# Rebalancing the second decoder's skip addition across Vector and GpSimd, and the order and engine split of the strip phase's value copies

A Trainium2 kernel in raw Bass, reviewed for correctness before it was run.

## The reference

~~~python
import numpy as np
import jax
import jax.numpy as jnp
def _softmax(x, axis=-1):
    return jax.nn.softmax(x, axis=axis)
def _gelu(x):
    return jax.nn.gelu(x, approximate=True)
def _silu(x):
    return jax.nn.silu(x)
def _sigmoid(x):
    return jax.nn.sigmoid(x)
def _layernorm(x, axis=-1, eps=1e-05):
    m = jnp.mean(x, axis=axis, keepdims=True)
    v = jnp.var(x, axis=axis, keepdims=True)
    return (x - m) / jnp.sqrt(v + eps)
def _scatter_add(tgt, idx, src, axis=0):
    return tgt.at[idx].add(src)
def _segment_sum(src, seg, n):
    return jax.ops.segment_sum(src, seg, n)
kernel_name = 'mk_conv_preact_d2_conv_nchw128_r2_6216d5'
def setup_inputs(seed: int=0):
    np.random.seed(seed)
    _w = jnp.asarray
    def _rec_inputs():
        import jax
        import jax.numpy as jnp
        _gk = jax.random.key(seed)
        x = -0.0003929 + 0.9999 * jax.random.normal(jax.random.fold_in(_gk, 1), (2, 64, 128, 128), jnp.float32)
        return x
    x = _rec_inputs()
    def _L0_conv_setup():
        import jax, jax.numpy as jnp
        import numpy as np
        from jax import lax
        BN_EPS = 0.001
        BN_S = float(1.0 / np.sqrt(1.0 + BN_EPS))
        DN = ('NCHW', 'OIHW', 'NCHW')
        def conv3(x, w, stride):
            return lax.conv_general_dilated(x, w, (stride, stride), [(1, 1), (1, 1)], dimension_numbers=DN)
        def conv1x1(x, w, stride):
            return lax.conv_general_dilated(x, w, (stride, stride), [(0, 0), (0, 0)], dimension_numbers=DN)
        def deconv2(x, w):
            n, c, h, wd = x.shape
            y = jnp.einsum('nchw,cokl->nohkwl', x, w)
            return y.reshape(n, w.shape[1], 2 * h, 2 * wd)
        def basic_block(x, w1, w2, stride=1, ds=None):
            out = jax.nn.relu(conv3(x, w1, stride) * BN_S)
            out = conv3(out, w2, 1) * BN_S
            identity = conv1x1(x, ds, stride) * BN_S if ds is not None else x
            return jax.nn.relu(out + identity)
        key = jax.random.key(seed)
        ks = jax.random.split(key, 18)
        D = 64
        w33 = lambda k: jax.random.normal(k, (D, D, 3, 3), jnp.float32) * 0.04
        w11 = lambda k: jax.random.normal(k, (D, D, 1, 1), jnp.float32) * 0.12
        wT = lambda k: jax.random.normal(k, (D, D, 2, 2), jnp.float32) * 0.06
        return {'x': jax.random.normal(ks[0], (2, D, 128, 128), jnp.float32), 'e0b0c1': w33(ks[1]), 'e0b0c2': w33(ks[2]), 'e0b1c1': w33(ks[3]), 'e0b1c2': w33(ks[4]), 'e1b0c1': w33(ks[5]), 'e1b0c2': w33(ks[6]), 'e1b0ds': w11(ks[7]), 'e1b1c1': w33(ks[8]), 'e1b1c2': w33(ks[9]), 'e2b0c1': w33(ks[10]), 'e2b0c2': w33(ks[11]), 'e2b0ds': w11(ks[12]), 'e2b1c1': w33(ks[13]), 'e2b1c2': w33(ks[14]), 'dec0w': wT(ks[15]), 'dec1w': wT(ks[16])}
    _L0_conv_all = _L0_conv_setup()
    _L0_conv_in = {k: v for k, v in _L0_conv_all.items() if k in ('e0b0c1', 'e0b0c2', 'e0b1c1', 'e0b1c2', 'e1b0c1', 'e1b0c2', 'e1b0ds', 'e1b1c1', 'e1b1c2', 'e2b0c1', 'e2b0c2', 'e2b0ds', 'e2b1c1', 'e2b1c2', 'dec0w', 'dec1w')}
    del _L0_conv_all
    def _L1_conv_setup():
        import jax, jax.numpy as jnp
        import numpy as np
        K = 3
        PAD = 1
        STRIDE = 1
        def _conv2d(x, w, b, stride, pad):
            y = jax.lax.conv_general_dilated(x, w, window_strides=(stride, stride), padding=[(pad, pad), (pad, pad)], dimension_numbers=('NCHW', 'OIHW', 'NCHW'))
            return y + b[None, :, None, None]
        def _deform_conv(x, offsets, w_def, stride, pad):
            B, C, H, W = x.shape
            Cout = w_def.shape[0]
            Ho, Wo = (offsets.shape[2], offsets.shape[3])
            K2 = K * K
            off = offsets.reshape(B, K2, 2, Ho, Wo)
            dy, dx = (off[:, :, 0], off[:, :, 1])
            k = jnp.arange(K2)
            iy = (k // K).astype(x.dtype)
            ix = (k % K).astype(x.dtype)
            hs = (jnp.arange(Ho) * stride - pad).astype(x.dtype)
            ws = (jnp.arange(Wo) * stride - pad).astype(x.dtype)
            py = hs[None, None, :, None] + iy[None, :, None, None] + dy
            px = ws[None, None, None, :] + ix[None, :, None, None] + dx
            y0 = jnp.floor(py)
            x0 = jnp.floor(px)
            wy = py - y0
            wx = px - x0
            x_flat = x.reshape(B, C, H * W)
            def gather(yi, xi, wgt):
                valid = (yi >= 0) & (yi < H) & (xi >= 0) & (xi < W)
                yic = jnp.clip(yi, 0, H - 1).astype(jnp.int32)
                xic = jnp.clip(xi, 0, W - 1).astype(jnp.int32)
                idx = (yic * W + xic).reshape(B, -1)
                g = jax.vmap(lambda xf, i: xf[:, i])(x_flat, idx)
                return g * (wgt * valid).reshape(B, 1, -1)
            val = gather(y0, x0, (1 - wy) * (1 - wx))
            val = val + gather(y0, x0 + 1, (1 - wy) * wx)
            val = val + gather(y0 + 1, x0, wy * (1 - wx))
            val = val + gather(y0 + 1, x0 + 1, wy * wx)
            val = val.reshape(B, C, K2, Ho, Wo)
            return jnp.einsum('bckhw,ock->bohw', val, w_def.reshape(Cout, C, K2))
        key = jax.random.key(seed)
        k1, k2, k3, k4 = jax.random.split(key, 4)
        B, C, H, W, Cout = (8, 64, 32, 32, 64)
        x = jax.random.normal(k1, (B, C, H, W), dtype=jnp.float32)
        w_off = jax.random.normal(k2, (2 * K * K, C, K, K), dtype=jnp.float32) * 0.01
        b_off = jax.random.normal(k3, (2 * K * K,), dtype=jnp.float32) * 0.01
        w_def = jax.random.normal(k4, (Cout, C, K, K), dtype=jnp.float32) * (1.0 / np.sqrt(C * K * K))
        return {'x': x, 'w_off': w_off, 'b_off': b_off, 'w_def': w_def}
    _L1_conv_all = _L1_conv_setup()
    _L1_conv_in = {k: v for k, v in _L1_conv_all.items() if k in ('w_off', 'b_off', 'w_def')}
    del _L1_conv_all
    return {'x': x, 'L0_conv_e0b0c1': _L0_conv_in['e0b0c1'], 'L0_conv_e0b0c2': _L0_conv_in['e0b0c2'], 'L0_conv_e0b1c1': _L0_conv_in['e0b1c1'], 'L0_conv_e0b1c2': _L0_conv_in['e0b1c2'], 'L0_conv_e1b0c1': _L0_conv_in['e1b0c1'], 'L0_conv_e1b0c2': _L0_conv_in['e1b0c2'], 'L0_conv_e1b0ds': _L0_conv_in['e1b0ds'], 'L0_conv_e1b1c1': _L0_conv_in['e1b1c1'], 'L0_conv_e1b1c2': _L0_conv_in['e1b1c2'], 'L0_conv_e2b0c1': _L0_conv_in['e2b0c1'], 'L0_conv_e2b0c2': _L0_conv_in['e2b0c2'], 'L0_conv_e2b0ds': _L0_conv_in['e2b0ds'], 'L0_conv_e2b1c1': _L0_conv_in['e2b1c1'], 'L0_conv_e2b1c2': _L0_conv_in['e2b1c2'], 'L0_conv_dec0w': _L0_conv_in['dec0w'], 'L0_conv_dec1w': _L0_conv_in['dec1w'], 'L1_conv_w_off': _L1_conv_in['w_off'], 'L1_conv_b_off': _L1_conv_in['b_off'], 'L1_conv_w_def': _L1_conv_in['w_def']}
def reference(x, L0_conv_e0b0c1, L0_conv_e0b0c2, L0_conv_e0b1c1, L0_conv_e0b1c2, L0_conv_e1b0c1, L0_conv_e1b0c2, L0_conv_e1b0ds, L0_conv_e1b1c1, L0_conv_e1b1c2, L0_conv_e2b0c1, L0_conv_e2b0c2, L0_conv_e2b0ds, L0_conv_e2b1c1, L0_conv_e2b1c2, L0_conv_dec0w, L0_conv_dec1w, L1_conv_w_off, L1_conv_b_off, L1_conv_w_def):
    import jax
    import jax.numpy as jnp
    def _L0_conv_ref(x, e0b0c1, e0b0c2, e0b1c1, e0b1c2, e1b0c1, e1b0c2, e1b0ds, e1b1c1, e1b1c2, e2b0c1, e2b0c2, e2b0ds, e2b1c1, e2b1c2, dec0w, dec1w):
        import jax, jax.numpy as jnp
        import numpy as np
        from jax import lax
        BN_EPS = 0.001
        BN_S = float(1.0 / np.sqrt(1.0 + BN_EPS))
        DN = ('NCHW', 'OIHW', 'NCHW')
        def conv3(x, w, stride):
            return lax.conv_general_dilated(x, w, (stride, stride), [(1, 1), (1, 1)], dimension_numbers=DN)
        def conv1x1(x, w, stride):
            return lax.conv_general_dilated(x, w, (stride, stride), [(0, 0), (0, 0)], dimension_numbers=DN)
        def deconv2(x, w):
            n, c, h, wd = x.shape
            y = jnp.einsum('nchw,cokl->nohkwl', x, w)
            return y.reshape(n, w.shape[1], 2 * h, 2 * wd)
        def basic_block(x, w1, w2, stride=1, ds=None):
            out = jax.nn.relu(conv3(x, w1, stride) * BN_S)
            out = conv3(out, w2, 1) * BN_S
            identity = conv1x1(x, ds, stride) * BN_S if ds is not None else x
            return jax.nn.relu(out + identity)
        x = basic_block(x, e0b0c1, e0b0c2)
        x = basic_block(x, e0b1c1, e0b1c2)
        f0 = x
        x = basic_block(x, e1b0c1, e1b0c2, stride=2, ds=e1b0ds)
        x = basic_block(x, e1b1c1, e1b1c2)
        f1 = x
        x = basic_block(x, e2b0c1, e2b0c2, stride=2, ds=e2b0ds)
        x = basic_block(x, e2b1c1, e2b1c2)
        x = (jax.nn.relu(deconv2(x, dec0w) * BN_S) + f1) * BN_S
        x = (jax.nn.relu(deconv2(x, dec1w) * BN_S) + f0) * BN_S
        return x
    def _L1_conv_ref(x, w_off, b_off, w_def):
        import jax, jax.numpy as jnp
        import numpy as np
        K = 3
        PAD = 1
        STRIDE = 1
        def _conv2d(x, w, b, stride, pad):
            y = jax.lax.conv_general_dilated(x, w, window_strides=(stride, stride), padding=[(pad, pad), (pad, pad)], dimension_numbers=('NCHW', 'OIHW', 'NCHW'))
            return y + b[None, :, None, None]
        def _deform_conv(x, offsets, w_def, stride, pad):
            B, C, H, W = x.shape
            Cout = w_def.shape[0]
            Ho, Wo = (offsets.shape[2], offsets.shape[3])
            K2 = K * K
            off = offsets.reshape(B, K2, 2, Ho, Wo)
            dy, dx = (off[:, :, 0], off[:, :, 1])
            k = jnp.arange(K2)
            iy = (k // K).astype(x.dtype)
            ix = (k % K).astype(x.dtype)
            hs = (jnp.arange(Ho) * stride - pad).astype(x.dtype)
            ws = (jnp.arange(Wo) * stride - pad).astype(x.dtype)
            py = hs[None, None, :, None] + iy[None, :, None, None] + dy
            px = ws[None, None, None, :] + ix[None, :, None, None] + dx
            y0 = jnp.floor(py)
            x0 = jnp.floor(px)
            wy = py - y0
            wx = px - x0
            x_flat = x.reshape(B, C, H * W)
            def gather(yi, xi, wgt):
                valid = (yi >= 0) & (yi < H) & (xi >= 0) & (xi < W)
                yic = jnp.clip(yi, 0, H - 1).astype(jnp.int32)
                xic = jnp.clip(xi, 0, W - 1).astype(jnp.int32)
                idx = (yic * W + xic).reshape(B, -1)
                g = jax.vmap(lambda xf, i: xf[:, i])(x_flat, idx)
                return g * (wgt * valid).reshape(B, 1, -1)
            val = gather(y0, x0, (1 - wy) * (1 - wx))
            val = val + gather(y0, x0 + 1, (1 - wy) * wx)
            val = val + gather(y0 + 1, x0, wy * (1 - wx))
            val = val + gather(y0 + 1, x0 + 1, wy * wx)
            val = val.reshape(B, C, K2, Ho, Wo)
            return jnp.einsum('bckhw,ock->bohw', val, w_def.reshape(Cout, C, K2))
        offsets = _conv2d(x, w_off, b_off, STRIDE, PAD)
        return _deform_conv(x, offsets, w_def, STRIDE, PAD)
    def _gn(v, G=32, eps=1e-05):
        B_, C_, H_, W_ = v.shape
        g = v.reshape(B_, G, C_ // G, H_, W_)
        m = jnp.mean(g, axis=(2, 3, 4), keepdims=True)
        s = jnp.var(g, axis=(2, 3, 4), keepdims=True)
        return ((g - m) / jnp.sqrt(s + eps)).reshape(v.shape)
    def _ln_c(v, eps=1e-06):
        m = jnp.mean(v, axis=1, keepdims=True)
        s = jnp.var(v, axis=1, keepdims=True)
        return (v - m) / jnp.sqrt(s + eps)
    def _ln_t(v, eps=1e-05):
        m = jnp.mean(v, axis=-1, keepdims=True)
        s = jnp.var(v, axis=-1, keepdims=True)
        return (v - m) / jnp.sqrt(s + eps)
    def _to_tokens(v):
        B_, C_, H_, W_ = v.shape
        return v.reshape(B_, C_, H_ * W_).transpose(0, 2, 1)
    def _from_tokens(t, like):
        B_, C_, H_, W_ = like.shape
        return t.transpose(0, 2, 1).reshape(B_, C_, H_, W_)
    x = x + _L0_conv_ref(_gn(x), L0_conv_e0b0c1, L0_conv_e0b0c2, L0_conv_e0b1c1, L0_conv_e0b1c2, L0_conv_e1b0c1, L0_conv_e1b0c2, L0_conv_e1b0ds, L0_conv_e1b1c1, L0_conv_e1b1c2, L0_conv_e2b0c1, L0_conv_e2b0c2, L0_conv_e2b0ds, L0_conv_e2b1c1, L0_conv_e2b1c2, L0_conv_dec0w, L0_conv_dec1w)
    x = x + _L1_conv_ref(_gn(x), L1_conv_w_off, L1_conv_b_off, L1_conv_w_def)
    return x
_drawn_inputs = setup_inputs
def setup_inputs(seed=0):
    import zlib
    import numpy as np
    out = dict(_drawn_inputs(seed))
    spreads = {}
    factors = {'L0_conv_e2b0c1': 2.736,
     'L0_conv_e2b0c2': 2.732,
     'L0_conv_e2b1c1': 3.601,
     'L0_conv_e2b1c2': 3.054,
     'L1_conv_b_off': 7.295}
    for name, (base, spread) in spreads.items():
        noise = np.random.default_rng([zlib.crc32(name.encode()), seed]).standard_normal(out[name].shape)
        drawn = base * np.exp(spread * noise) if base else spread * noise
        out[name] = jnp.asarray(drawn.astype(out[name].dtype))
    for name, factor in factors.items():
        out[name] = (out[name] * factor).astype(out[name].dtype)
    return out
~~~

## The kernel before

This version passed the check below.

Parts that the change does not touch are left out, as marked.

~~~python
from contextlib import ExitStack
import numpy as np
import concourse.bass as bass
from concourse import mybir
F32 = mybir.dt.float32
BF16 = mybir.dt.bfloat16
I32 = mybir.dt.int32
ACT = mybir.ActivationFunctionType
ALU = mybir.AluOpType
AX = mybir.AxisListType
P = 128
BN_S = float(1.0 / np.sqrt(1.0 + 0.001))
IMAGES, CH, H0, W0 = 2, 64, 128, 128
BANK = 512
RING = 4
GN_EPS = 1e-5
CROSS = 3
K = 3
TAPS = K * K
PS = 4
REACH = 2
HALO = REACH + 1
WIN = PS + 2 * HALO
WPX = WIN * WIN
PHASES = PS
LEAD = 4
QUADS = W0 // PHASES + 2
WIN_GROUPS = [(max(PHASES * q - (LEAD - HALO), 0), min(PHASES * (q + 1) - (LEAD - HALO), WIN)) for q in range(3)]
PADH = H0 + 2 * HALO
STRIPS = H0 // PS
PATCHES = W0 // PS
OFFC = 2 * TAPS
PARTS = 3
BC_K = PARTS * OFFC + 3
ODD_AT = 32
CONV1 = ["e0b0c1", "e0b0c2", "e0b1c1", "e0b1c2", "e1b0c2", "e1b1c1", "e1b1c2", "e2b0c2", "e2b1c1", "e2b1c2"]
CONV2 = ["e1b0c1", "e2b0c1"]
UNITS = IMAGES * TAPS
DIST_RING = 6
POOL_UNITS = [n for n in range(UNITS) if n % 6 != 5]
DVE_UNITS = [n for n in range(UNITS) if n % 6 == 5]
GROUP = 3
GROUPS = -(-PATCHES // GROUP)
FIRST_GROUP_AT = UNITS - GROUPS
TAP_PAIRS = -(-TAPS // 2)
FIRST_WEIGHED_AT = FIRST_GROUP_AT - TAP_PAIRS
ACT_GROUPS = [1, 3, 5, 7, 10]
DVE_GROUPS = [g for g in range(GROUPS) if g not in ACT_GROUPS]
SUM_BANK = 6
VAL_BANKS = (4, 5, 7)
YSTEP = 8
CHUNKS = H0 // YSTEP
TILES8 = H0 // 8
class Level:
    def __init__(self, side):
        self.side = side
        self.pairs = side // 2
        self.pitch = side + 2
        self.rows = BANK // side
        self.tiles = self.pairs // self.rows
FULL, HALF, QUART = Level(H0), Level(H0 // 2), Level(H0 // 4)
LAYERS = [("e0b0c1", 16), ("e0b0c2", 16), ("e0b1c1", 16), ("e0b1c2", 16), ("e1b0c1", 4), ("e1b0c2", 4), ("e1b1c1", 4),
          ("e1b1c2", 4), ("e2b0c1", 1), ("e2b0c2", 1), ("e2b1c1", 1), ("e2b1c2", 1), ("dec0", 4), ("dec1", 16), ("off", 8)]
PE_AT, PE_TILES = {}, 0
for _n, _t in LAYERS:
    PE_AT[_n] = PE_TILES
    PE_TILES += _t
DVE_AT, DVE_TILES = {}, 0
for _n, _t in [("norm1", 17), ("e0b0c2", 16), ("e0b1c2", 16), ("e1b1c2", 4), ("e2b1c2", 1), ("dec0", 4), ("dec1", 16),
               ("norm2", 17)]:
    DVE_AT[_n] = DVE_TILES
    DVE_TILES += _t
ACT_AT, ACT_TILES = {}, 0
for _n, _t in [("e0b0c1", 16), ("e0b1c1", 16), ("e1b0c1", 4), ("e1b0c2", 4), ("e1b1c1", 4), ("e2b0c1", 1), ("e2b0c2", 1),
               ("e2b1c1", 1), ("dec0", 4), ("dec1", 16), ("off", 8)]:
    ACT_AT[_n] = ACT_TILES
    ACT_TILES += _t
def loop(eng, start, end):
    if end - start == 1:
        yield start
# ... lines 81 to 83 left out
def build(nc, x, w1, w2, wds, wdec, woff, boff, wdef, wtaps, gmat, ident, sel, rampc, selg, places, out):
    es = ExitStack()
    with es:
        E = es.enter_context
# ... lines 88 to 103 left out
        LIMIT = nc.sbuf_usable_end
        base = (nc.sbuf_base + 31) // 32 * 32
        arena = E(nc.sbuf_tensor("arena", [P, (LIMIT - base) // 4 - 8], F32))
# ... lines 107 to 110 left out
        maps_start = m.at
        xm, xc = m("xm", [P, 64, 130]), m("xc", [P, 66, 130])
        t_start = m.at
        tm, tc = m("tm", [P, 64, 130]), m("tc", [P, 66, 130])
# ... lines 115 to 127 left out
        turn = Map(m.at)
        tmp = m("tmp", [P, 4, BANK])
        turned = turn("turned", [P, 2, 2, BANK])
        off32 = split("off32", [P, 2, BANK])
# ... lines 132 to 163 left out
        g_x1 = m3("g_x1", [CH, BANK])
        g_out = m3("g_out", [CH, BANK])
        X, T = (FULL, xm, xc), (FULL, tm, tc)
        HX, HT = (HALF, hxm, hxc), (HALF, htm, htc)
        QX, QT = (QUART, qxm, qxc), (QUART, qtm, qtc)
        psum = E(nc.psum_tensor("psum", [P, 8, BANK], F32))
        TURN_BANK, STAT_BANK = RING, RING + 2
        def sem(name):
            return E(nc.semaphore(name))
        w_first = sem("w_first")
        w_in = sem("w_in")
        c_in = sem("c_in")
        x_in = [sem(f"x_in{q}") for q in range(4)]
        raw_in = [sem(f"raw_in{q}") for q in range(2)]
        x1_out = sem("x1_out")
        pe_tiles = sem("pe_tiles")
        act_tiles = sem("act_tiles")
        dve_tiles = sem("dve_tiles")
        dve_step = sem("dve_step")
        stat_cols = sem("stat_cols")
        stat_sum = sem("stat_sum")
        var_ready = sem("var_ready")
        root_ready = sem("root_ready")
        cross_made = sem("cross_made")
        stats_in = sem("stats_in")
        rows_free = sem("rows_free")
        freed = sem("freed")
        raw_added = sem("raw_added")
        final_rows = sem("final_rows")
        borders = sem("borders")
        turn_done = sem("turn_done")
        turn_taken = sem("turn_taken")
        pm_out = [sem(f"pm_out{i}") for i in range(2)]
        off_ready = sem("off_ready")
        pool_step = sem("pool_step")
        off_split = sem("off_split")
        parts_out = [sem(f"parts_out{i}") for i in range(2)]
        sel_in = sem("sel_in")
        offs_in = [sem(f"offs_in{i}") for i in range(2)]
        win_in = [sem(f"win_in{i}") for i in range(2)]
        x1_in = [sem(f"x1_in{i}") for i in range(2)]
        dist_made = sem("dist_made")
        dist_abs = sem("dist_abs")
        hats_made = sem("hats_made")
        prod_pool = sem("prod_pool")
        prod_dve = sem("prod_dve")
        vals_made = sem("vals_made")
        vals_dve = sem("vals_dve")
        vals_act = sem("vals_act")
        strip_conv = sem("strip_conv")
        strip_sum = sem("strip_sum")
        out_done = [sem(f"out_done{i}") for i in range(2)]
        excess_done = sem("excess_done")
        carried = sem("carried")
        zeros_set = sem("zeros_set")
# ... lines 219 to 235 left out
        MARGIN_SEMS = [x1_out, *pm_out, *out_done, g_stored, *parts_out]
        MARGIN, ONE = 16, 1
        ONE_SEMS = [final_rows, raw_added, g_hats, g_conv, g_sampled, g_abs, g_sum, g_taken]
        x1d = nc.dram_tensor("x1d", [IMAGES, CH, H0, W0], F32, kind="Internal").ap()
        pixd = nc.dram_tensor("pixd", [IMAGES, PADH, PHASES, QUADS, CH], F32, kind="Internal").ap()
        offd = nc.dram_tensor("offd", [IMAGES, TILES8, 2, ODD_AT, PARTS, BANK], BF16, kind="Internal").ap()
        RELU, IDENT = ACT.Relu, ACT.Identity
        rows_of = lambda t, par: t[:, par::2, :]
        def bank(b):
            return psum[:, b, :]
        def by_rows(ap, level):
            return ap.rearrange("p (r w) -> p r w", w=level.side)
        def margins(eng):
            n = 0
            for b in range(IMAGES):
                for row, quad in ((0, 0), (HALO + H0, QUADS - 1)):
# ... lines 252 to 255 left out
                    n += 2
        def settled(eng):
            eng.sem_inc(carried, 1)
        def general(eng, unit, end=None):
            eng.wait_ge(flag_set, 1)
# ... lines 261 to 268 left out
        def group_taken(s, g):
            counted, mine = (vals_act, ACT_GROUPS) if g in ACT_GROUPS else (vals_dve, DVE_GROUPS)
            return counted, len(mine) * s + (mine.index(g) + 1)
        def copy_group(s, j, g, copy):
# ... lines 273 to 286 left out
        def _(sp):
            def load_x(b, q):
# ... lines 289 to 291 left out
                for par in range(2):
                    src = x[bass.ds(b, 1), :, 32 * q + par:32 * q + 32:2, :].rearrange("b c r w -> (b c) r w")
                    sp.dma_start(xm[64 * par:64 * par + 64, 16 * q:16 * q + 16, 1:129], src).then_inc(x_in[q], 16)
            def raw_rows(b, q):
                if q >= 2:
                    sp.wait_ge(raw_added, ONE + (b * 4 + q - 1))
                else:
                    sp.wait_ge(raw_added, ONE + (b * 4))
                    settled(sp)
                    for s in range(2):
# ... lines 302 to 315 left out
            def x1_rows(b, q):
                sp.wait_ge(final_rows, ONE + (b * 4 + q + 1))
                for par in range(2):
                    dst = x1d[bass.ds(b, 1), :, 32 * q + par:32 * q + 32:2, :].rearrange("b c r w -> (b c) r w")
                    sp.dma_start(dst, xm[64 * par:64 * par + 64, 16 * q:16 * q + 16, 1:129]).then_inc(x1_out, 16)
            def load_offs(t, slot):
                for b in range(IMAGES):
# ... lines 323 to 400 left out
            for margin in MARGIN_SEMS[3:]:
                sp.wait_ge(margin, MARGIN)
            sp.wait_ge(act_tiles, IMAGES * ACT_TILES + RING)
            sp.wait_ge(dve_tiles, IMAGES * DVE_TILES + RING)
            sp.wait_ge(pe_tiles, IMAGES * PE_TILES)
            sp.wait_ge(turn_done, IMAGES * 16)
# ... lines 407 to 427 left out
            def g_unit(b, t, opar, u):
# ... lines 429 to 435 left out
                with sp.Fori(0, TAPS) as k:
                    with sp.Fori(0, CHUNKS) as y:
                        n = u * (TAPS * CHUNKS) + (k * CHUNKS + y)
                        sp.wait_ge(g_sampled, ONE + (n))
                        for phase in range(PHASES):
                            src = pixd[bass.ds(b, 1), bass.ds(YSTEP * y + HALO, YSTEP), phase, 1:1 + PATCHES, :]
                            sp.dma_start(g_rows[PATCHES * phase:PATCHES * (phase + 1)],
                                         src.rearrange("b r w c -> w (b r) c")).then_inc(g_rows_in, 16)
                sp.wait_ge(g_sum, ONE + (u + 1))
                sp.dma_start(rows(out), g_out[:].rearrange("c (i w) -> c i w", w=W0)).then_inc(g_stored, 16)
            sp.wait_ge(strip_sum, STRIPS)
# ... lines 447 to 453 left out
        def _(pe):
            def after(sem_, per_image, b, n):
                pe.wait_ge(sem_, b * per_image + (n + RING))
            def own_and_prev(b, layer, prev, it, u, tiles):
                psem, pper, ptot, pT = prev
# ... lines 459 to 466 left out
            def conv3(b, layer, src, mats, prev, extra=None):
                L, M, C = src
                n = L.rows
                T_ = L.tiles
# ... lines 471 to 487 left out
            WHOLE, HALVES = slice(0, P), (slice(0, CH), slice(CH, P))
            def halves(src, opar, j0, n, taps, Ld):
                return src.rearrange("p (j two) w -> p j two w", two=2)[:, bass.ds(j0, n), opar, taps:taps + 2 * Ld.side:2]
            def conv3_s2(b, layer, src, dst, which, prev):
                L, M, C = src
                D = dst[0]
# ... lines 494 to 511 left out
            def deconv(b, layer, src, which, prev):
                L, M, _ = src
# ... lines 514 to 530 left out
            with pe.Fori(0, IMAGES) as b:
                group_sums(2 * b)
                pe.wait_ge(w_first, 16)
                for it in loop(pe, 0, 4):
                    for u in range(4):
                        after(dve_tiles, DVE_TILES, b, 4 * it + (u + 2))
                        pe.wait_ge(act_tiles, b * ACT_TILES + (4 * it + (u + 1)))
                        i0 = (4 * it + u) * 4
                        todo = [(WHOLE, w1s[:, 0, kx, :], xm[:, bass.ds(i0, 4), kx:kx + 128]) for kx in range(3)]
# ... lines 540 to 556 left out
                for it in range(2):
                    for u in range(4):
                        after(dve_tiles, DVE_TILES, b, 8 * it + (DVE_AT["norm2"] + 2 * u + 3))
                        pe.wait_ge(act_tiles, b * ACT_TILES + (4 * it + (ACT_AT["off"] + u + 1)))
                        todo = []
                        for kx in range(3):
# ... lines 563 to 611 left out
            def weigh(s, j, ks):
                if ks[0] == 0:
                    pe.wait_ge(vals_dve, len(DVE_GROUPS) * (s + 1))
                    pe.wait_ge(vals_act, len(ACT_GROUPS) * (s + 1))
                    if not (isinstance(s, int) and s == 0):
                        pe.wait_ge(strip_sum, s)
# ... lines 618 to 625 left out
            def strip_step(s, j, t_next, s_next):
                for n in range(UNITS):
# ... lines 628 to 631 left out
                    elif n >= FIRST_WEIGHED_AT and not (isinstance(s, int) and s == 0):
                        weigh(s - 1, 1 - j[0], [n - FIRST_WEIGHED_AT])
            def quad(h, first=False, last=False):
                for r in range(4):
                    s, j = 4 * h + r, r % 2
# ... lines 637 to 642 left out
                    strip_step(s, (j, win_count), t_next, None if end else s_next)
            pe.wait_ge(act_tiles, IMAGES * ACT_TILES + RING)
            pe.wait_ge(sel_in, 16 * (1 + 2 * IMAGES + 1 + 2))
            for n in range(UNITS):
# ... lines 647 to 656 left out
            def g_unit(b, t, opar, u):
                pe.wait_ge(g_offs_in, u * 32 + 32)
                for k in range(TAPS):
                    tap = u * TAPS + k
                    pe.wait_ge(g_abs, ONE + (2 * tap))
                    for axis in range(2):
                        mm = pe.matmul(psum[:, axis, :], g_sel[:, 2 * k + axis, :], g_offs[:], start=True, stop=True)
                    mm.then_inc(g_dist, 1)
                    pe.wait_ge(g_taken, ONE + (tap))
                    acc = psum[0:CH, 2, :]
                    pe.matmul(acc, g_zero[:], g_nought[:], start=True, stop=False, skip_group_check=True)
                    with pe.Fori(0, CHUNKS) as y:
                        n = tap * CHUNKS + y
                        pe.wait_ge(g_rows_in, 64 * n + 64)
                        pe.wait_ge(g_hats, ONE + (n + 1))
                        for r in range(YSTEP):
                            mm = pe.matmul(acc, g_rows[:, r, :], g_hat[:, r, :], start=False, stop=False,
                                           skip_group_check=True)
                        mm.then_inc(g_sampled, 1)
                    pe.wait_ge(g_taken, ONE + (tap + 1))
                    if k == 0:
                        pe.wait_ge(g_sum, ONE + (u))
                    settled(pe)
                    pe.matmul(psum[0:CH, 3, :], g_wdef[:, k, :], g_val[:], start=k == 0, stop=k == TAPS - 1,
# ... lines 681 to 684 left out
        def _(act):
            def relu_rows(b, layer, dst):
                L, M, C = dst
                n = L.rows
                for it in loop(act, 0, max(L.tiles // 4, 1)):
                    for u in range(min(L.tiles, 4)):
# ... lines 691 to 696 left out
                        act.activation(C[64:128, bass.ds(i0 + 2, n), inner], src[64:128], RELU,
                                       scale=BN_S).then_inc(act_tiles, 1)
            def relu_tmp(b, layer, L, scale):
                for it in loop(act, 0, L.tiles):
                    for u in range(4):
                        act.wait_ge(pe_tiles, b * PE_TILES + (4 * it + (PE_AT[layer] + u + 1)))
                        act.wait_ge(dve_tiles, b * DVE_TILES + (4 * it + (DVE_AT[layer] + u + 1)))
                        act.activation(tmp[:, u, :], bank((PE_AT[layer] + u) % RING), RELU,
                                       scale=scale).then_inc(act_tiles, 1)
            def root(n):
                act.wait_ge(var_ready, n + 1)
                act.activation(gn[:, 6:7], gn[:, 5:6], ACT.Sqrt).then_inc(root_ready, 1)
            act.dma_start(w1s[:, 0], w1[:, 0]).then_inc(w_first, 16)
            act.nop().then_inc(act_tiles, RING)
            act.nop().then_inc(turn_taken, 2)
            act.wait_ge(c_in, 3 * 16)
            with act.Fori(0, IMAGES) as b:
# ... lines 714 to 729 left out
                for it in loop(act, 0, 2):
                    for u in range(4):
# ... lines 732 to 736 left out
                        act.activation(offp[:, s, 0, :], bank(u), IDENT, bias=boffs[:, 0:1])
                        act.activation(offa[:], bank(u), ACT.Abs, bias=boffs[:, 0:1]).then_inc(act_tiles, 1)
                        act.wait_ge(act_tiles, b * ACT_TILES + (4 * it + (RING + ACT_AT["off"] + u + 1)))
                        act.activation(offa[:], offa[:], RELU, bias=boffs[:, 1:2],
                                       accum_out=excess[:, bass.ds(b, 1), bass.ds(n, 1)].rearrange("p b t -> p (b t)")
# ... lines 742 to 748 left out
            act.wait_ge(excess_done, 8 * IMAGES)
            act.nop().then_inc(act_tiles, 1)
            def absolute(s, n, first=False):
                act.wait_ge(dist_made, UNITS * s + (n + 1))
                if n >= DIST_RING or not first:
# ... lines 754 to 759 left out
                act.activation(dist_at(s, n), psum[:, slot:slot + 2, :], ACT.Abs).then_inc(dist_abs, 1)
            def strip_step(s, j, first=False, second=False, last=False):
                for n in range(UNITS):
                    if not last:
# ... lines 764 to 779 left out
            def g_unit(b, t, opar, u):
                with act.Fori(0, TAPS) as k:
                    tap = u * TAPS + k
                    act.wait_ge(g_dist, tap + 1)
                    act.wait_ge(g_hats, ONE + (tap * CHUNKS))
                    act.activation(g_hat_x[:], psum[:, 0, :], ACT.Abs).then_inc(g_abs, 1)
                    act.activation(g_y[:], psum[:, 1, :], ACT.Copy).then_inc(g_abs, 1)
            general(act, g_unit)
        @block.vector
        def _(dve):
            def add_relu_rows(b, layer, dst, s0):
                L, M, C = dst
                n = L.rows
                for it in loop(dve, 0, max(L.tiles // 4, 1)):
                    for u in range(min(L.tiles, 4)):
# ... lines 795 to 799 left out
                        dve.scalar_tensor_tensor(out=rows, in0=src, scalar=BN_S, in1=rows, op0=ALU.mult,
                                                 op1=ALU.add).then_inc(dve_step, 1)
                        dve.wait_ge(dve_step, b * STEPS + (4 * it + (s0 + u + 1)))
                        dve.tensor_scalar(C[0:64, bass.ds(i0, n), inner], M[0:64, bass.ds(i0, n), inner], 0.0, None, ALU.max)
                        dve.tensor_scalar(C[64:128, bass.ds(i0 + 2, n), inner], M[64:128, bass.ds(i0, n), inner], 0.0, None,
                                          ALU.max).then_inc(cross_made, 1)
                        dve.wait_ge(cross_made, b * CROSSES + (4 * it + (CROSS_AT[layer] + u + 1)))
                        dve.tensor_scalar(rows, rows, 0.0, None, ALU.max).then_inc(dve_tiles, 1)
            S_GN1, S_C2, S_C4, S_C8, S_C12, S_D0 = 0, 7, 23, 39, 43, 44
            S_D1 = S_D0 + 4
            S_GN2 = S_D1
            STEPS = S_GN2 + 7
            def group_stats(b, j, s0):
# ... lines 813 to 822 left out
                dve.scalar_tensor_tensor(out=gn[:, 4:5], in0=gn[:, 1:2], scalar=gn[:, 1:2], in1=mv[:, 1:2], op0=ALU.mult,
                                         op1=ALU.add).then_inc(stat_cols, 1)
                dve.wait_ge(stat_sum, 4 * b + (2 * j + 2))
                dve.tensor_scalar(gn[:, 5:6], psum[:, STAT_BANK, 1:2], GN_EPS, None, ALU.add).then_inc(var_ready, 1)
                dve.wait_ge(root_ready, 2 * b + (j + 1))
                dve.reciprocal(gn[:, 7:8], gn[:, 6:7]).then_inc(dve_step, 1)
# ... lines 829 to 831 left out
                step(5)
                dve.tensor_scalar(gn[:, 8:9], gn[:, 8:9], -0.5, 1.5, ALU.mult, ALU.add).then_inc(dve_step, 1)
                step(6)
                dve.tensor_tensor(gn[:, 9:10], gn[:, 7:8], gn[:, 8:9], ALU.mult).then_inc(dve_step, 1)
                step(7)
                settled(dve)
            CROSS_AT = {"norm1": 0, "e0b0c2": 16, "e0b1c2": 32, "e1b1c2": 48, "e2b1c2": 52}
            CROSSES = 53
            def normalise(b, dst):
                L, M, C = dst
                def rows(it, last):
                    i0 = it * 4
                    inner = slice(1, 129)
                    for o, s in ((C[0:64, bass.ds(i0, 4), inner], slice(0, 64)),
                                 (C[64:128, bass.ds(i0 + 2, 4), inner], slice(64, 128)),
                                 (M[:, bass.ds(i0, 4), inner], slice(0, 128))):
                        if M is xm and s.stop - s.start == 128:
                            ins.then_inc(cross_made, 1)
                            dve.wait_ge(cross_made, b * CROSSES + it + 1)
                        ins = dve.tensor_scalar(o, xm[s, bass.ds(i0, 4), inner], gn[s, 2:3], gn[s, 9:10], ALU.subtract,
                                                ALU.mult)
                    ins.then_inc(dve_tiles, 2 if last else 1)
                def quarter(q, last):
                    for u in range(4):
                        rows(4 * q + u, last and u == 3)
                    if M is tm:
                        dve.wait_ge(dve_tiles, b * DVE_TILES + (4 * q + (RING + DVE_AT["norm2"] + 4)))
                        dve.sem_inc(rows_free, 1)
                with dve.Fori(0, 3) as q:
                    quarter(q, False)
                quarter(3, True)
            def dec0_rows(b):
                for u in range(4):
                    par, l = divmod(u, 2)
                    dve.wait_ge(act_tiles, b * ACT_TILES + (RING + ACT_AT["dec0"] + u + 1))
                    rows = hxm[:, par::2, 1 + l:1 + l + 64:2]
                    dve.tensor_tensor(rows, by_rows(tmp[:, u, :], QUART), rows, ALU.add).then_inc(dve_step, 1)
                    dve.wait_ge(dve_step, b * STEPS + (S_D0 + u + 1))
                    dve.tensor_scalar(rows, rows, BN_S, None, ALU.mult).then_inc(dve_tiles, 1)
            def add_raw(b):
                dve.wait_ge(pe_tiles, b * PE_TILES + PE_AT["e1b1c1"])
                settled(dve)
                for it in loop(dve, 0, 2):
                    for half in range(2):
                        dve.wait_ge(raw_in[half], b * 64 + (32 * it + 32))
                        for c in range(4):
                            rows = xm[:, bass.ds(32 * it + (16 * half + 4 * c), 4), 1:129]
                            ins = dve.scalar_tensor_tensor(out=rows, in0=rows, scalar=BN_S, in1=raw[:, half, 4 * c:4 * c + 4, :],
                                                           op0=ALU.mult, op1=ALU.add)
                        ins.then_inc(raw_added, 1)
            def dec1_rows(b):
                dve.wait_ge(raw_added, ONE + (4 * b + 4))
                settled(dve)
                for it in loop(dve, 0, 2):
                    for half in range(2):
                        pairs = xm[:, bass.ds(32 * it + 16 * half, 16), :]
                        for u in range(4):
                            par, l = divmod(u, 2)
                            dve.wait_ge(act_tiles, b * ACT_TILES + (8 * it + (RING + ACT_AT["dec1"] + 4 * half + u + 1)))
                            rows = pairs[:, par::2, 1 + l:1 + l + 128:2]
                            dve.tensor_tensor(rows, by_rows(tmp[:, u, :], HALF), rows, ALU.add).then_inc(dve_tiles, 1)
                        dve.wait_ge(dve_tiles, b * DVE_TILES + (8 * it + (RING + DVE_AT["dec1"] + 4 * half + 4)))
                        for c in range(4):
                            rows = xm[:, bass.ds(32 * it + (16 * half + 4 * c), 4), 1:129]
                            ins = dve.bn_stats(stats[:, bass.ds(8 * it + (4 * half + c), 1), :].rearrange("p a s -> p (a s)"), rows)
                        ins.then_inc(final_rows, 1)
            dve.nop().then_inc(dve_tiles, RING)
            dve.memset(xm[:, :, 0:130:129], 0.0)
            dve.memset(xc[:, :, 0:130:129], 0.0)
            dve.memset(xc[:, 1:65:63, 1:129], 0.0)
            with dve.Fori(0, IMAGES) as b:
                for q in range(4):
                    dve.wait_ge(x_in[q], b * 32 + 32)
                    for c in range(4):
                        t = 4 * q + c
                        ins = dve.bn_stats(stats[:, t, :], xm[:, 4 * t:4 * t + 4, 1:129])
                ins.then_inc(stats_in, 1)
                dve.wait_ge(stats_in, b + 1)
                settled(dve)
                group_stats(b, 0, S_GN1)
                normalise(b, X)
                add_relu_rows(b, "e0b0c2", X, S_C2)
                add_relu_rows(b, "e0b1c2", X, S_C4)
                add_raw(b)
                add_relu_rows(b, "e1b1c2", HX, S_C8)
                add_relu_rows(b, "e2b1c2", QX, S_C12)
                dec0_rows(b)
                dec1_rows(b)
                dve.wait_ge(final_rows, ONE + (4 * b + 4))
                settled(dve)
                group_stats(b, 1, S_GN2)
                dve.wait_ge(borders, b * 2 + 3)
                settled(dve)
                normalise(b, T)
            dve.memset(far[:, 1:2], 1.0).then_inc(far_sum_step, 1)
            dve.wait_ge(act_tiles, IMAGES * ACT_TILES + RING + 1)
            dve.tensor_reduce(far[:, 0:1], excess[:].rearrange("p b t -> p (b t)"), AX.X, ALU.add).then_inc(far_sum_step, 1)
            dve.wait_ge(far_sum_step, 2)
            dve.nop().then_inc(far_sum, 1)
            dve.wait_ge(far_total, 1)
            dve.tensor_scalar(flag[:], psum[0:1, STAT_BANK, 0:1], 0.0, None, ALU.is_gt).then_inc(flag_set, 1)
            def hats(s, n):
                dve.wait_ge(dist_abs, UNITS * s + (n + 1))
                d = dist_at(s, n)
                dve.tensor_scalar(d, d, 1.0, 1.0, ALU.min, ALU.subtract).then_inc(hats_made, 1)
            def product(s, j, n, first=False):
                b, k = divmod(n, TAPS)
                if n == DVE_UNITS[0] and not first:
                    dve.wait_ge(vals_made, GROUPS * (s - 1))
                dve.wait_ge(hats_made, UNITS * s + (n + 1))
                d = dist_at(s, n)
                dve.tensor_tensor(hat[:, j, b, k, :], d[:, 0, :], d[:, 1, :], ALU.mult).then_inc(prod_dve, 1)
            def take_values(s, j, g, first=False):
                if g == DVE_GROUPS[0] and not first:
                    dve.wait_ge(strip_conv, s - 1)
                dve.wait_ge(vals_made, GROUPS * s + (g + 1))
                copy_group(s, j, g, dve.tensor_copy).then_inc(vals_dve, 1)
            def strip_result(s, j, uses):
                dve.wait_ge(strip_conv, s + 1)
                dve.wait_ge(x1_in[j], uses * 16)
                dve.wait_ge(out_done[j], MARGIN + ((uses - 1) * 16))
                rows = lambda t: t[:, j, :].rearrange("c (i two w) -> c two i w", two=2, w=W0)
                dve.tensor_tensor(rows(outt), psum[:, SUM_BANK, :].rearrange("c (two i w) -> c two i w", two=2, w=W0),
                                  rows(x1t), ALU.add).then_inc(strip_sum, 1)
            def strip_step(s, j, uses, first=False, second=False, last=False):
                for n in range(UNITS):
                    if not last:
                        hats(s + 1, n)
                        if n - 1 in DVE_UNITS:
                            product(s + 1, 1 - j, n - 1, first)
                        if n == UNITS - 1 and n in DVE_UNITS:
                            product(s + 1, 1 - j, n, first)
                    if n - FIRST_GROUP_AT in DVE_GROUPS:
                        take_values(s, j, n - FIRST_GROUP_AT, first or second)
                    if n == FIRST_GROUP_AT + 1 and not first:
                        strip_result(s - 1, 1 - j, uses if j else uses - 1)
            for n in range(UNITS):
                hats(0, n)
                if n in DVE_UNITS:
                    product(0, 0, n, True)
            dve.wait_ge(freed, 1)
            dve.memset(val[CH:P, :, :, TAP_PAIRS - 1], 0.0)
            strip_step(0, 0, 1, first=True)
            strip_step(1, 1, 1, second=True)
            with dve.Fori(1, STRIPS // 2 - 1) as h:
                strip_step(2 * h, 0, h + 1)
                strip_step(2 * h + 1, 1, h + 1)
            strip_step(STRIPS - 2, 0, STRIPS // 2)
            strip_step(STRIPS - 1, 1, STRIPS // 2, last=True)
            strip_result(STRIPS - 1, 1, STRIPS // 2)
            G_STEPS = 1 + 5 * CHUNKS
            def g_unit(b, t, opar, u):
                with dve.Fori(0, TAPS) as k:
                    tap = u * TAPS + k
                    def step(n):
                        dve.wait_ge(g_step, tap * G_STEPS + n)
                    dve.wait_ge(g_abs, ONE + (2 * tap + 2))
                    dve.tensor_scalar(g_hat_x[:], g_hat_x[:], 1.0, 1.0, ALU.min, ALU.subtract).then_inc(g_step, 1)
                    step(1)
                    settled(dve)
                    with dve.Fori(0, CHUNKS) as y:
                        for r in range(YSTEP):
# ... lines 994 to 1001 left out
                        step(5 * y + 5)
                        dve.wait_ge(g_sampled, ONE + (tap * CHUNKS + y))
                        for r in range(YSTEP):
                            ins = dve.tensor_tensor(g_hat[:, r, :], g_t[:, r, :], g_hat_x[:], ALU.mult)
                        ins.then_inc(g_hats, 1)
                        dve.wait_ge(g_hats, ONE + (tap * CHUNKS + y + 1))
                        dve.nop().then_inc(g_step, 1)
                    dve.wait_ge(g_sampled, ONE + (tap * CHUNKS + CHUNKS))
                    dve.wait_ge(g_conv, ONE + (tap))
                    dve.tensor_copy(g_val[:], psum[0:CH, 2, :]).then_inc(g_taken, 1)
                dve.wait_ge(g_conv, ONE + (u * TAPS + TAPS))
                dve.wait_ge(g_x1_in, u * 16 + 16)
                dve.wait_ge(g_stored, MARGIN + (u * 16))
                dve.tensor_tensor(g_out[:], psum[0:CH, 3, :], g_x1[:], ALU.add).then_inc(g_sum, 1)
            dve.wait_ge(strip_sum, STRIPS)
            general(dve, g_unit)
        @block.gpsimd
        def _(pool):
            def border(lvl):
                L, M, C = lvl
                last = L.pitch - 1
                pool.memset(M[:, :, 0:L.pitch:last], 0.0)
                pool.memset(C[:, :, 0:L.pitch:last], 0.0)
                return pool.memset(C[:, 1:L.pairs + 1:L.pairs - 1, 1:last], 0.0)
            pool.memset(zeros[:], 0.0).then_inc(zeros_set, 1)
            pool.nop().then_inc(off_split, 2)
            border(T).then_inc(borders, 1)
            with pool.Fori(0, IMAGES) as b:
                pool.wait_ge(pe_tiles, b * PE_TILES + PE_AT["e1b0c1"])
                settled(pool)
                for lvl in (HX, HT, QX, QT):
                    ins = border(lvl)
                ins.then_inc(borders, 1)
                pool.wait_ge(pe_tiles, b * PE_TILES + PE_AT["off"])
                settled(pool)
                border(T).then_inc(borders, 1)
                for it in loop(pool, 0, 4):
                    for u in range(2):
                        pool.wait_ge(act_tiles, b * ACT_TILES + (2 * it + (RING + ACT_AT["off"] + u + 1)))
                        def step(k):
                            pool.wait_ge(pool_step, b * 24 + (6 * it + (3 * u + k)))
                            settled(pool)
                        pool.tensor_tensor(offr[:, u, :], off32[:, u, :], offp[:, u, 0, :], ALU.subtract).then_inc(pool_step, 1)
                        step(1)
                        pool.tensor_copy(offp[:, u, 1, :], offr[:, u, :]).then_inc(pool_step, 1)
                        step(2)
                        pool.tensor_tensor(offp[:, u, 2, :], offr[:, u, :], offp[:, u, 1, :], ALU.subtract).then_inc(pool_step, 1)
                        step(3)
                        pool.nop().then_inc(off_split, 1)
            def products(s, j, first=False):
                if not first:
                    pool.wait_ge(vals_made, GROUPS * (s - 1))
                for n in POOL_UNITS:
                    b, k = divmod(n, TAPS)
                    pool.wait_ge(hats_made, UNITS * s + (n + 1))
                    d = dist_at(s, n)
                    pool.tensor_tensor(hat[:, j, b, k, :], d[:, 0, :], d[:, 1, :], ALU.mult).then_inc(prod_pool, 1)
            products(0, 0, True)
            products(1, 1, True)
            with pool.Fori(1, STRIPS // 2) as h:
                products(2 * h, 0)
                products(2 * h + 1, 1)
            pool.wait_ge(strip_sum, STRIPS)
            pool.memset(g_zero[:], 0.0)
            pool.memset(g_nought[:], 0.0).then_inc(g_const, 16)
    return nc
W_DMAS = -(-(len(CONV1) - 1) // 3) + 4
# ... lines 1069 to 1115 left out
def kernel(**inputs):
# ... lines 1117 to 1160 left out
    aps = [nc.dram_tensor(n, a.shape, mybir.dt.from_np(a.dtype), kind="ExternalInput").ap() for n, a in arrays.items()]
    out = nc.dram_tensor("out", [IMAGES, CH, H0, W0], F32, kind="ExternalOutput").ap()
# ... lines 1163 to 1166 left out
~~~

## The change

The change takes load off the Vector engine in one phase and re-deals and reorders its work in another. In the second deconvolution, GpSimd now adds the fourth of each four parity tiles to `xm`; Vector adds the other three, waits for GpSimd through a new semaphore, and keeps the `dve_tiles` count at four per group. In the strip phase, the split of value groups between ScalarE and VectorE is re-dealt. Vector also empties a value bank before it starts the next hat computation, so TensorE gets its bank back sooner.

~~~diff
--- before.py
+++ after.py
@@ -43,9 +43,9 @@
 GROUPS = -(-PATCHES // GROUP)
 FIRST_GROUP_AT = UNITS - GROUPS
 TAP_PAIRS = -(-TAPS // 2)
 FIRST_WEIGHED_AT = FIRST_GROUP_AT - TAP_PAIRS
-ACT_GROUPS = [1, 3, 5, 7, 10]
+ACT_GROUPS = [0, 2, 4, 7, 10]
 DVE_GROUPS = [g for g in range(GROUPS) if g not in ACT_GROUPS]
 SUM_BANK = 6
 VAL_BANKS = (4, 5, 7)
 YSTEP = 8
@@ -187,8 +187,9 @@
         cross_made = sem("cross_made")
         stats_in = sem("stats_in")
         rows_free = sem("rows_free")
         freed = sem("freed")
+        pool_added = sem("pool_added")
         raw_added = sem("raw_added")
         final_rows = sem("final_rows")
         borders = sem("borders")
         turn_done = sem("turn_done")
@@ -884,13 +885,15 @@
                 settled(dve)
                 for it in loop(dve, 0, 2):
                     for half in range(2):
                         pairs = xm[:, bass.ds(32 * it + 16 * half, 16), :]
-                        for u in range(4):
+                        for u in range(3):
                             par, l = divmod(u, 2)
                             dve.wait_ge(act_tiles, b * ACT_TILES + (8 * it + (RING + ACT_AT["dec1"] + 4 * half + u + 1)))
                             rows = pairs[:, par::2, 1 + l:1 + l + 128:2]
                             dve.tensor_tensor(rows, by_rows(tmp[:, u, :], HALF), rows, ALU.add).then_inc(dve_tiles, 1)
+                        dve.wait_ge(pool_added, b * 4 + (2 * it + half + 1))
+                        dve.sem_inc(dve_tiles, 1)
                         dve.wait_ge(dve_tiles, b * DVE_TILES + (8 * it + (RING + DVE_AT["dec1"] + 4 * half + 4)))
                         for c in range(4):
                             rows = xm[:, bass.ds(32 * it + (16 * half + 4 * c), 4), 1:129]
                             ins = dve.bn_stats(stats[:, bass.ds(8 * it + (4 * half + c), 1), :].rearrange("p a s -> p (a s)"), rows)
@@ -954,16 +957,16 @@
                 dve.tensor_tensor(rows(outt), psum[:, SUM_BANK, :].rearrange("c (two i w) -> c two i w", two=2, w=W0),
                                   rows(x1t), ALU.add).then_inc(strip_sum, 1)
             def strip_step(s, j, uses, first=False, second=False, last=False):
                 for n in range(UNITS):
+                    if n - FIRST_GROUP_AT in DVE_GROUPS:
+                        take_values(s, j, n - FIRST_GROUP_AT, first or second)
                     if not last:
                         hats(s + 1, n)
                         if n - 1 in DVE_UNITS:
                             product(s + 1, 1 - j, n - 1, first)
                         if n == UNITS - 1 and n in DVE_UNITS:
                             product(s + 1, 1 - j, n, first)
-                    if n - FIRST_GROUP_AT in DVE_GROUPS:
-                        take_values(s, j, n - FIRST_GROUP_AT, first or second)
                     if n == FIRST_GROUP_AT + 1 and not first:
                         strip_result(s - 1, 1 - j, uses if j else uses - 1)
             for n in range(UNITS):
                 hats(0, n)
@@ -1031,8 +1034,16 @@
                 settled(pool)
                 for lvl in (HX, HT, QX, QT):
                     ins = border(lvl)
                 ins.then_inc(borders, 1)
+                pool.wait_ge(raw_added, ONE + (4 * b + 4))
+                settled(pool)
+                for it in loop(pool, 0, 2):
+                    for half in range(2):
+                        pool.wait_ge(act_tiles, b * ACT_TILES + (8 * it + (RING + ACT_AT["dec1"] + 4 * half + 4)))
+                        settled(pool)
+                        rows = xm[:, bass.ds(32 * it + 16 * half, 16), :][:, 1::2, 2:2 + 128:2]
+                        pool.tensor_tensor(rows, by_rows(tmp[:, 3, :], HALF), rows, ALU.add).then_inc(pool_added, 1)
                 pool.wait_ge(pe_tiles, b * PE_TILES + PE_AT["off"])
                 settled(pool)
                 border(T).then_inc(borders, 1)
                 for it in loop(pool, 0, 4):
~~~

## The check

The check is the build for the chip, then a run in the instruction-level simulator with its race detector on. The run must end, and the outputs must be finite and agree with the reference within bounds. The ways it can end:

A. it passes
B. a data race: two accesses to the same memory (SBUF, PSUM or DRAM) that nothing orders, a PSUM bank conflict among them
C. a semaphore race: a wait that different increments can meet, or an increment or clear that is not ordered with a wait and can change what the wait sees
D. deadlock or hang: instructions wait on each other for ever, whether the build finds the cycle, the simulator stops, or the run times out
E. NaN or inf turns up in an output or on the way
F. wrong values: finite, but they differ from the reference by more than the check allows
G. a read of memory that was never written or still holds another tile's data, or an access out of bounds
H. the build refuses the kernel: no space, an operand or instruction that the hardware rules do not allow, or a check of the builder such as low-precision accumulation
I. the chip stops the program with an error

## The review, before the run

**Count of `dve_tiles`.** Each half of dec1 used to give four increments from four adds. It now gives three from adds and one from `dve.sem_inc(dve_tiles, 1)`. That is 16 per image, so `DVE_TILES`, norm2's waits and SP's final wait still fit.

**Order of those increments (least trusted).** The three adds increment on completion. The fourth comes from a semaphore instruction that follows only `dve.wait_ge(pool_added, ...)`. Per the Trainium skill, page "PSUM — Partial Sum Buffer", semaphore ops run on the sequencer, which waits for earlier instructions to be dispatched, not completed.

Nothing in the `pool_added` chain depends on Vector's current adds. GpSimd waits for `act_tiles` at u=3, and ScalarE's u=3 waits for PE and for the previous group's `dve_tiles`. So the `sem_inc` is not ordered after the u=2 add.

ScalarE consumes intermediate values of this semaphore. `relu_tmp` waits for `4 * it + (DVE_AT[layer] + u + 1)` before it overwrites `tmp[:, u, :]`. With the initial RING of 4, its u=2 wait in the next group needs three increments of this group. These can be u0, u1, u2, or u0, u1 and the `sem_inc`. In the second case `tmp[:, 2, :]` may be overwritten while Vector still reads it.

In time the order is probably benign: GpSimd's add starts only after ScalarE's u=3 tile, and u=2 has usually finished by then. It is still not enforced.

Elsewhere the file waits first. `normalise` waits on `dve_tiles` before `sem_inc(rows_free, 1)`, and ScalarE waits on `excess_done` before its last nop on `act_tiles`. A wait for the third increment before the `sem_inc`, or a separate semaphore for slot 3, would close the hole. Vector's own wait for +4 needs all four increments and is sound.

**`pool_added`.** There are four increments per image, waited at `b * 4 + (2 * it + half + 1)`. GpSimd is the only writer. Safe.

**`xm`.** GpSimd's slice `[:, 1::2, 2:2 + 128:2]` equals the old u=3 slice (par=1, l=1), shape [128, 8, 64], matching `by_rows(tmp[:, 3, :], HALF)`. It is element-disjoint from u=0..2. Earlier writes and PE reads are covered by `raw_added` at ONE + 4b + 4. `bn_stats`, and through `final_rows` the stores, follow `pool_added`. Safe.

**`tmp[:, 3]`.** GpSimd waits for the same `act_tiles` value Vector used. ScalarE's reuse needs the fourth increment, which comes after `pool_added`. Safe.

**Deadlock in stage one.** GpSimd sets the HX/HT/QX/QT borders before it waits on `raw_added`, so PE can reach `e1b1c1` and release `add_raw`. `border(T)` still follows dec1 and precedes norm2's `borders` wait. No cycle.

**Group split.** GROUPS is 11. ScalarE keeps five groups and Vector six, now [1, 3, 5, 6, 8, 9]. `weigh` and `group_taken` use lengths and indices, so counts follow. The `strip_conv` guard uses `DVE_GROUPS[0]`. ScalarE's matching guard is in omitted lines and is presumed to be as general.

**`take_values` before `hats`.** Vector at step n waits for group n-7 of strip s. If PE forms that group at step n, it needs banks freed about three groups earlier and distances whose hats are already issued. `strip_result` at n=8 still comes after the conv issued at n=2..6. No cycle is visible. Arithmetic and hat order are unchanged.

**Build and numerics.** GpSimd touches only SBUF fp32. The add has the same operands as before. One extra semaphore should fit.

The remaining doubt is whether the detector separates a sequencer increment from completions on the same engine. If it treats them as one ordered stream, the version passes.

A 35%, B 8%, C 47%, D 3%, E 0.5%, F 2.5%, G 1%, H 2.5%, I 0.5%.

Forecast: C.

## The result

The version failed with a semaphore race.

~~~text
SemaphoreRace: DVE (I-7652) increments semaphore 112:dve_tiles from 65 to 66 and is not ordered after Activation (I-5718)'s wait for it >= 63, which can be met by DVE (I-7610) (incremented it to 63) and also by this update: on hardware the wait may pass after either.
~~~

## The repair

A later version passed the same check. Against the failing version:

~~~diff
--- before.py
+++ after.py
@@ -182,19 +182,18 @@
         dve_step = sem("dve_step")
         stat_cols = sem("stat_cols")
         stat_sum = sem("stat_sum")
         var_ready = sem("var_ready")
         root_ready = sem("root_ready")
         cross_made = sem("cross_made")
         stats_in = sem("stats_in")
         rows_free = sem("rows_free")
         freed = sem("freed")
-        pool_added = sem("pool_added")
         raw_added = sem("raw_added")
         final_rows = sem("final_rows")
         borders = sem("borders")
         turn_done = sem("turn_done")
         turn_taken = sem("turn_taken")
         pm_out = [sem(f"pm_out{i}") for i in range(2)]
         off_ready = sem("off_ready")
         pool_step = sem("pool_step")
         off_split = sem("off_split")
@@ -880,25 +879,23 @@
                             ins = dve.scalar_tensor_tensor(out=rows, in0=rows, scalar=BN_S, in1=raw[:, half, 4 * c:4 * c + 4, :],
                                                            op0=ALU.mult, op1=ALU.add)
                         ins.then_inc(raw_added, 1)
             def dec1_rows(b):
                 dve.wait_ge(raw_added, ONE + (4 * b + 4))
                 settled(dve)
                 for it in loop(dve, 0, 2):
                     for half in range(2):
                         pairs = xm[:, bass.ds(32 * it + 16 * half, 16), :]
-                        for u in range(3):
+                        for u in range(4):
                             par, l = divmod(u, 2)
                             dve.wait_ge(act_tiles, b * ACT_TILES + (8 * it + (RING + ACT_AT["dec1"] + 4 * half + u + 1)))
                             rows = pairs[:, par::2, 1 + l:1 + l + 128:2]
                             dve.tensor_tensor(rows, by_rows(tmp[:, u, :], HALF), rows, ALU.add).then_inc(dve_tiles, 1)
-                        dve.wait_ge(pool_added, b * 4 + (2 * it + half + 1))
-                        dve.sem_inc(dve_tiles, 1)
                         dve.wait_ge(dve_tiles, b * DVE_TILES + (8 * it + (RING + DVE_AT["dec1"] + 4 * half + 4)))
                         for c in range(4):
                             rows = xm[:, bass.ds(32 * it + (16 * half + 4 * c), 4), 1:129]
                             ins = dve.bn_stats(stats[:, bass.ds(8 * it + (4 * half + c), 1), :].rearrange("p a s -> p (a s)"), rows)
                         ins.then_inc(final_rows, 1)
             dve.nop().then_inc(dve_tiles, RING)
             dve.memset(xm[:, :, 0:130:129], 0.0)
             dve.memset(xc[:, :, 0:130:129], 0.0)
             dve.memset(xc[:, 1:65:63, 1:129], 0.0)
@@ -1029,26 +1026,18 @@
             pool.memset(zeros[:], 0.0).then_inc(zeros_set, 1)
             pool.nop().then_inc(off_split, 2)
             border(T).then_inc(borders, 1)
             with pool.Fori(0, IMAGES) as b:
                 pool.wait_ge(pe_tiles, b * PE_TILES + PE_AT["e1b0c1"])
                 settled(pool)
                 for lvl in (HX, HT, QX, QT):
                     ins = border(lvl)
                 ins.then_inc(borders, 1)
-                pool.wait_ge(raw_added, ONE + (4 * b + 4))
-                settled(pool)
-                for it in loop(pool, 0, 2):
-                    for half in range(2):
-                        pool.wait_ge(act_tiles, b * ACT_TILES + (8 * it + (RING + ACT_AT["dec1"] + 4 * half + 4)))
-                        settled(pool)
-                        rows = xm[:, bass.ds(32 * it + 16 * half, 16), :][:, 1::2, 2:2 + 128:2]
-                        pool.tensor_tensor(rows, by_rows(tmp[:, 3, :], HALF), rows, ALU.add).then_inc(pool_added, 1)
                 pool.wait_ge(pe_tiles, b * PE_TILES + PE_AT["off"])
                 settled(pool)
                 border(T).then_inc(borders, 1)
                 for it in loop(pool, 0, 4):
                     for u in range(2):
                         pool.wait_ge(act_tiles, b * ACT_TILES + (2 * it + (RING + ACT_AT["off"] + u + 1)))
                         def step(k):
                             pool.wait_ge(pool_step, b * 24 + (6 * it + (3 * u + k)))
                             settled(pool)
~~~

## Which parts matter

Each of these was run through the same check:

- only the part of the repair at lines 889 to 889 (from `for u in range(3):`) of the failing version: failed with a data race ("RaceCondition: Single-core race (core 0) / READ(xm_52) without proper synchronization with prior op WRITE(xm_52) which is DVE instruction #253, but this READ is only synchronized with DVE instructions through #249. / Prior Instruction I-7650 : DVE TensorTensor out=[dt.float32@xm_52_set:R[DVE_tmp_7655][[8320, 128], [260, 8], [2, 64]]] in=[dt.float32@tmp_70_set+1536:[[2048, 128], [1, 512]], dt.float32@xm_52_set:R[DVE_tmp_7655][[8320, 128], [260, 8], [2, 64]]] op=AluOpType.add  update:S[dve_tiles]++1")
- only the part of the repair at lines 894 to 895 (from `dve.wait_ge(pool_added, b * 4 + (2 * it + half + 1))`) of the failing version: deadlocked ("DeadlockException: Deadlock detected! / simulate(): machine quiescent with 10 timeline(s) still parked — deadlock: /   core 0 I-167: parked on SemWait { wait: SyncWait { sync_type: semaphore, id: 124, ant_name: Some("final_rows"), wait_mode: sem_ge_imm, wait_value: Some(2), wait_reg: None }, receive_overhead_ns: 0 }")
- only the part of the repair at lines 1038 to 1045 (from `pool.wait_ge(raw_added, ONE + (4 * b + 4))`) of the failing version: deadlocked ("DeadlockException: Deadlock detected! / simulate(): machine quiescent with 10 timeline(s) still parked — deadlock: /   core 0 I-167: parked on SemWait { wait: SyncWait { sync_type: semaphore, id: 124, ant_name: Some("final_rows"), wait_mode: sem_ge_imm, wait_value: Some(2), wait_reg: None }, receive_overhead_ns: 0 }")
- the repair without its part at lines 191 to 191 (from `pool_added = sem("pool_added")`) of the failing version: passed the check
- the repair without its part at lines 889 to 889 (from `for u in range(3):`) of the failing version: deadlocked ("DeadlockException: Deadlock detected! / simulate(): machine quiescent with 10 timeline(s) still parked — deadlock: /   core 0 I-167: parked on SemWait { wait: SyncWait { sync_type: semaphore, id: 123, ant_name: Some("final_rows"), wait_mode: sem_ge_imm, wait_value: Some(2), wait_reg: None }, receive_overhead_ns: 0 }")

## Why

**The count.** `dve.nop().then_inc(dve_tiles, RING)` puts 4 on the semaphore. The tiles before dec1 add 17 + 16 + 16 + 4 + 1 + 4 = 58, which is `DVE_AT["dec1"]`. In the first image dec1 therefore starts at 62.

In its first group the three adds take the count to 63, 64 and 65, and `dve.sem_inc(dve_tiles, 1)` takes it to 66. By this count I-7610 is the u=0 add and I-7652 is the `sem_inc`.

The wait for 63 fits `relu_tmp`: 4·it + 58 + u + 1 = 63 at it=1, u=0. There ScalarE asks whether Vector has finished with `tmp[:, 0, :]` before it writes that slot again.

**The fault.** The adds increment when they complete. Of the waits in front of the `sem_inc`, none is for these adds; the last is `dve.wait_ge(pool_added, b * 4 + (2 * it + half + 1))`. GpSimd's add waits for ScalarE's u=3 tile, and in the first group that tile waits for `dve_tiles` >= 62. Nothing on this chain needs any of Vector's three adds to be complete.

The `sem_inc` may thus land while the count is still 62 and make it 63. ScalarE's wait would then pass although the u=0 add has not finished reading `tmp[:, 0, :]`. The waits for 64 and 65 have the same weakness. The one for 66 does not, because it needs all four increments.

**The repair.** It gives the fourth tile back to Vector, and all four increments again come from adds on one engine. The race is cured, because no sequencer increment of `dve_tiles` is left in the group. The price is that the work no longer moves to GpSimd.

The parts depend on each other through the counts:

- `range(4)` alone makes five increments per group. The group's wait for start + 4 can then pass with one add outstanding. The run reports a data race on `xm` after the add that reads `tmp` at offset 1536 = 3·512, which is u=3. The message does not name the reader. GpSimd's add fits, since it now repeats the same rows and waits for none of these adds. `bn_stats` is possible too, but its wait covers at least the first three adds, while the message has the read synchronized only through #249 and the write at #253.
- Dropping only the `pool_added` wait and the `sem_inc` leaves three increments. Vector's wait for 66 comes before the `bn_stats` calls and their `final_rows` increment in code order, and it stops at 65. SP's `x1_rows` wait for `final_rows` >= 2 is therefore never met.
- Dropping only GpSimd's block leaves `pool_added` at 0. Vector stops at its wait for 1, which comes before the same `final_rows` increment.
- The repair without `range(4)` again leaves three increments per group and deadlocks at the same SP wait.

The declaration of `pool_added` has nothing to do with the fault, since the repair passes with it left in. The new `ACT_GROUPS` and the move of `take_values` also stay in the passing version.

**What is not settled.** No run kept GpSimd's add and ordered the increment. A candidate (not run) is a wait in front of the `sem_inc` for `dve_tiles` at the group's start + 3. After that wait the increment could no longer stand in for an unfinished add. The file has a passing pattern close to it: ScalarE waits on `excess_done` before `act.nop().then_inc(act_tiles, 1)`.

## On a chip

It could do harm on a chip: the PSUM page of the Trainium skill says semaphore operations run on the sequencer, which waits for earlier instructions to be dispatched and not completed, so ScalarE could overwrite a `tmp` slot that Vector is still adding from, with silently wrong sums. The code as printed allows this: while Vector runs one group's `bn_stats`, ScalarE and GpSimd may already finish the next group's u=3 tile, so `pool_added` can be met before Vector's adds of that group. How often it would happen was not run.

## The review in hindsight

The forecast was right. The deciding step was to ask what the `pool_added` chain implies about Vector's own adds, with the answer "the `sem_inc` is not ordered after the u=2 add", and then to find a waiter on intermediate values in `relu_tmp`.

Two flaws remain. The review worked out only the u=2 wait. The same chain leaves all three adds unordered, and the tool named the u=0 wait at 63. Putting numbers in (4 + 58 = 62, then 63 to 66) would have shown that.

The second is the sentence "In time the order is probably benign: GpSimd's add starts only after ScalarE's u=3 tile, and u=2 has usually finished by then." It assumed that Vector keeps pace with ScalarE. Between groups Vector runs four `bn_stats` calls after its `dve_tiles` wait. ScalarE is released by that same count, so it and GpSimd may get through the next group's u=3 tile before Vector starts u=0.

## What to carry to other kernels

When a piece of work moves to another engine and a bare `sem_inc` replaces its increment on a counting semaphore, check every wait on the values in between, not only the wait on the total. An increment by the sequencer is not ordered behind the completion of its own engine's earlier instructions unless something, such as a wait on their increments or a drain, makes it so. Keep the total per trip equal to what the waits expect: here the run with one increment too many, in which the fourth add was also done twice, ended in a data race, and the runs with one too few ended in a deadlock.
